# A change to a kernel

A Trainium2 kernel in Tile for eight cores. Each change is traced through the code before it is run; then its result is given, and at the end why.

## The inputs

From the reference program:

~~~python
kernel_name = 'mk_conv_attn_hybrid_d2_conv_nhwc128_r2_903b48'
~~~

The reference program's inputs, by name, type and shape, before any split over the cores:

~~~text
x: bfloat16 [16, 32, 32, 64]
L0_conv_gn_scale: bfloat16 [64]
L0_conv_gn_bias: bfloat16 [64]
L0_conv_wq: bfloat16 [64, 64]
L0_conv_bq: bfloat16 [64]
L0_conv_wk: bfloat16 [64, 64]
L0_conv_bk: bfloat16 [64]
L0_conv_wv: bfloat16 [64, 64]
L0_conv_bv: bfloat16 [64]
L0_conv_wo: bfloat16 [64, 64]
L0_conv_bo: bfloat16 [64]
L1_attn_Wq: bfloat16 [64, 64]
L1_attn_Wk: bfloat16 [64, 64]
L1_attn_Wv: bfloat16 [64, 64]
L1_ffn_gate_w: bfloat16 [32, 64]
L1_ffn_gate_b: bfloat16 [32]
L1_ffn_weight1: bfloat16 [32, 65, 256]
L1_ffn_weight2: bfloat16 [32, 257, 64]
~~~

## The kernel

This version passes the check below.

~~~python
import heapq
import numpy as np
import ml_dtypes
from contextlib import ExitStack
from concourse import mybir, bass
from concourse.libnrt import PhysicalAddress, get_dma_mask_from_physical, logical_to_physical_core_id
A = mybir.AluOpType
F = mybir.ActivationFunctionType
E = mybir.EngineType
AX = mybir.AxisListType.X
BF = mybir.dt.bfloat16
F32 = mybir.dt.float32
I32 = mybir.dt.int32
BIG = 1e30
LATER = 3000.0
FIRST = 30000.0
POST = ("ggga", "ggga", "xxxa", "vvva", "ggga", "xgga", "xdxa", "smvb")
def input_shard_spec():
    return {"x": (("core_a", "core_b", "hbm"), None, None, None)}
def constants():
    i, k = np.arange(128)[:, None], np.arange(128)[None, :]
    parts = [
        ("ident", np.eye(128)),
        ("grp", np.where(i // 4 == k // 4, 1.0 / 4096, 0.0)),
        ("trim", np.where(i <= k, 0.0, -BIG)),
        ("ones", np.ones((128, 128))),
        ("fold", np.where(i % 64 == np.arange(64)[None, :], 1.0, 0.0)),
        ("par", np.where(i // 64 == np.arange(32)[None, :] % 2, 1.0, 0.0)),
        ("fold32", np.where(i % 32 == np.arange(32)[None, :], 1.0, 0.0)),
        ("cen", np.concatenate([np.eye(128, 64) - 1.0 / 64, np.full((128, 1), 1.0 / 64)], axis=1)),
    ]
    at, rng = 0, {}
    for n, a in parts:
        rng[n] = (at, at + a.shape[1])
        at += a.shape[1]
    return np.concatenate([a for _, a in parts], axis=1).astype(ml_dtypes.bfloat16), rng
class Root:
    def __init__(self, shape, make, tag=None, bufs=0, psum=False, at=0.0):
        self.shape, self.make, self.tag, self.bufs, self.psum, self.at = shape, make, tag, bufs, psum, at
        self.tile, self.log, self.left, self.free = None, [], 0, 0.0
        self.log_ops, self.open, self.f32, self.by = set(), False, False, None
    def __getitem__(self, idx):
        return Ref(self, idx if isinstance(idx, tuple) else (idx,))
    def get(self):
        if self.tile is None:
            self.tile = self.make()
        return self.tile
class Ref:
    def __init__(self, root, idx, chain=()):
        self.root, self.idx, self.chain = root, idx, chain
        box, size = [], 1
        for d, n in enumerate(root.shape):
            i = idx[d] if d < len(idx) else slice(None)
            r = range(n)[i] if isinstance(i, slice) else range(i, i + 1)
            box.append((min(r), max(r) + 1))
            size *= len(r) if d else 1
        self.box, self.size = ([(0, n) for n in root.shape] if root.psum else box), size
    def _with(self, *c):
        return Ref(self.root, self.idx, self.chain + (c,))
    def __getitem__(self, idx):
        return self._with("__getitem__", (idx,), {})
    def __getattr__(self, name):
        if name not in ("rearrange", "unsqueeze", "to_broadcast", "bitcast"):
            raise AttributeError(name)
        return lambda *a, **k: self._with(name, a, k)
    def get(self):
        x = self.root.get()[self.idx]
        for name, a, k in self.chain:
            x = getattr(x, name)(*a, **k)
        return x
class Op:
    def __lt__(self, other):
        return self.n < other.n
    def __init__(self, n, engs, method, args, kw):
        self.n, self.engs, self.method, self.args, self.kw = n, engs, method, args, kw
        self.deps, self.users, self.roots = {}, [], []
class Plan:
    LAT = {("PE", "PE"): 0.0, ("DVE", "DVE"): 127.0, ("ACT", "ACT"): 143.0, ("POOL", "POOL"): 100.0, ("POOL", "DVE"): 80.0, ("ACT", "DVE"): 142.0}
    WARM, warm = 230.0, None
    def __init__(self, engines):
        self.engines, self.ops, self.direct, self.clock, self.tags, self.boost, self.phase = engines, [], False, {}, {}, 0.0, 0
    def __getattr__(self, name):
        raise AttributeError(name)
    def engine(self, name):
        plan = self
        class Proxy:
            def __getattr__(self, method):
                return lambda *a, **k: plan.call(name, method, a, k)
        return Proxy()
    def cost(self, eng, method, writes, reads, kw):
        n = max([r.size for r in writes + reads])
        out = writes[0]
        if eng == "PE":
            cols = (kw_or(reads, 1).size if method == "matmul" else 128)
            f32 = reads[0].root.f32
            return max(27.0, cols / 1.94) * (4 if f32 else 1) + (100 if f32 else 0)
        if eng == "ACT":
            ptr = sum(isinstance(kw.get(k), Ref) for k in ("bias", "scale", "accum_out"))
            return 52 + 0.833 * n + 93 * ptr + (42 if n < 8 else 0)
        if eng == "DVE":
            if method == "bn_stats":
                return 135.0
            if method == "bn_aggr":
                return 75.0
            if method == "memset":
                return 10 + n * (0.26 if not out.root.f32 else 0.52)
            half = not out.root.f32 and all(not r.root.f32 for r in reads) and method in ("tensor_copy", "tensor_tensor")
            if method == "scalar_tensor_tensor" or (method == "tensor_scalar" and isinstance(kw.get("scalar2"), Ref)):
                return 60 + 1.29 * out.size
            m = out.size if method in ("tensor_copy", "tensor_tensor", "tensor_scalar", "memset") else n
            return 64 + m * (0.52 if half else 1.05)
        if method == "memset":
            return 30 + n * 0.9
        if kw.get("op") == A.pow:
            return 983.0
        if method == "tensor_copy":
            return 60 + 1.1 * n
        return 80 + 2.3 * out.size
    def call(self, eng, method, args, kw):
        engs = eng.split("|")
        if self.direct:
            return self.emit("DVE" if engs[0] == "POOL" else engs[0], method, args, kw)
        op = Op(len(self.ops), engs, method, args, kw)
        pos = [a for a in args if isinstance(a, Ref)]
        named = {k: x for k, x in kw.items() if isinstance(x, Ref)}
        writes = [named[k] for k in ("out", "accum_out") if k in named]
        if not writes:
            writes, pos = pos[:1], pos[1:]
        reads = pos + [x for k, x in named.items() if k not in ("out", "accum_out")]
        op.durs = {e: 1283.0 if method == "preload_act_table_set" else self.cost(e, method, writes, reads, kw) for e in engs}
        op.at, op.boost, op.crit, op.phase = 0.0, self.boost, False, self.phase
        for refs, wr in ((reads, False), (writes, True)):
            for r in refs:
                root = r.root
                op.at = max(op.at, root.at)
                if op not in root.log_ops:
                    root.log_ops.add(op)
                    root.left += 1
                    op.roots.append(root)
                for other, box, w in root.log:
                    if other is not op and (w or wr) and all(a < d and c < b for (a, b), (c, d) in zip(box, r.box)):
                        self.dep(op, other)
        for refs, wr in ((reads, False), (writes, True)):
            for r in refs:
                r.root.log.append((op, r.box, wr))
        self.ops.append(op)
        return op
    def emit(self, eng, method, args, kw):
        f = lambda x: x.get() if isinstance(x, Ref) else x
        if eng == "ACT" and method == "tensor_copy":
            method = "copy"
        return getattr(self.engines[eng], method)(*[f(a) for a in args], **{k: f(x) for k, x in kw.items()})
    def dep(self, op, other, lat=None):
        if other not in op.deps:
            other.users.append(op)
            op.deps[other] = lat
    def lat(self, a, b):
        return self.LAT.get((a, b), 195.0 if a == "PE" else 180.0)
    def start(self, op, e):
        start = max([self.clock.get(e, 0.0), op.at] + [d.end + (self.lat(d.eng, e) if l is None else l) for d, l in op.deps.items()])
        for root in op.roots:
            if root.psum and root.by not in (None, e):
                start = max(start, root.free + self.lat(root.by, e))
            if root.tag and not root.open:
                used = self.tags.setdefault(root.tag, [])
                if root.tag == "psum_m" and any(d not in root.log_ops and not hasattr(d, "end") for o in root.log_ops if o.engs == ["PE"] for d in o.deps):
                    return None
                if len(used) >= root.bufs:
                    old = used[-root.bufs]
                    if old.left:
                        return None
                    start = max(start, old.free + 60.0)
        return start
    def issue(self, phase):
        busy = self.clock
        for op in reversed(self.ops):
            op.level = min(op.durs.values()) + max([150.0 + u.level if op.deps is not None and u.deps[op] is None else u.deps[op] + u.level
                                                    for u in op.users if hasattr(u, "level")], default=0.0)
        ops = [op for op in self.ops if op.phase == phase]
        waiting = {op: sum(not hasattr(d, "end") for d in op.deps) for op in ops}
        ready = {e: [op for op in ops if e in op.engs and waiting[op] == 0] for e in self.engines}
        exps = sum(op.crit for op in ops)
        left = len(ops)
        while left:
            best = None
            for e, lst in ready.items():
                cand = [(st, -op.level - op.boost, op) for op in lst for st in (self.start(op, e),) if st is not None]
                if not cand:
                    continue
                first, _, lead = min(cand)
                slack = max(40.0, min(160.0, 0.3 * lead.durs[e]))
                start, _, op = min((c for c in cand if c[0] <= first + slack), key=lambda c: c[1:])
                if best is None or start < best[0]:
                    best = (start, op, e)
            if best is None:
                raise RuntimeError("no instruction can start")
            start, op, e = best
            if len(op.engs) > 1:
                def finish(e2):
                    st = self.start(op, e2)
                    queue = sum(o.durs[e2] for o in ready[e2] if o is not op and o.level + o.boost > op.level + op.boost and len(o.engs) == 1)
                    return st + op.durs[e2] + 1.0 * queue
                e = min(op.engs, key=finish)
                start = self.start(op, e)
            op.eng = e
            if e == "PE" and self.warm:
                for _ in range(int((start - busy.get(e, 400.0) - 60.0) // self.WARM)):
                    self.warm()
            op.end = start + op.durs[e]
            busy[e] = op.end
            exps -= op.crit
            for root in op.roots:
                if root.tag and not root.open:
                    root.open = True
                    self.tags.setdefault(root.tag, []).append(root)
                root.left -= 1
                root.free, root.by = max(root.free, op.end), e
            for e2 in op.engs:
                ready[e2].remove(op)
            for u in op.users:
                if u in waiting:
                    waiting[u] -= 1
                    if waiting[u] == 0:
                        for e2 in u.engs:
                            ready[e2].append(u)
            self.emit(e, op.method, op.args, op.kw)
            left -= 1
        self.ops = [op for op in self.ops if op.phase != phase]
def kw_or(reads, i):
    return reads[i] if len(reads) > i else reads[-1]
def kernel(tc, ins, outs):
    nc = tc.nc
    plan = Plan({"DVE": nc.vector, "ACT": nc.scalar, "POOL": nc.gpsimd, "PE": nc.tensor})
    v, s, g, t, vg, va, vga = [plan.engine(n) for n in ("DVE", "ACT", "POOL", "PE", "DVE|POOL", "DVE|ACT", "DVE|POOL|ACT")]
    x = ins["x"].rearrange("b h w c -> b (h w) c")
    out = outs[0].rearrange("b h w c -> b (h w) c")
    cnp, crng = constants()
    ncst = cnp.shape[1]
    c_dram = nc.inline_tensor(cnp, name="consts")
    with ExitStack() as ctx:
        cp = ctx.enter_context(tc.sbuf_pool(name="consts", bufs=1))
        wp = ctx.enter_context(tc.sbuf_pool(name="work", bufs=1))
        pp = ctx.enter_context(tc.sbuf_pool(name="probs", bufs=12))
        ps_s = ctx.enter_context(tc.psum_pool(name="ps_s", bufs=3))
        ps_w = ctx.enter_context(tc.psum_pool(name="ps_w", bufs=1))
        ps_o = ctx.enter_context(tc.psum_pool(name="ps_o", bufs=2))
        ps_m = ctx.enter_context(tc.psum_pool(name="ps_m", bufs=2))
        dp = ctx.enter_context(tc.tile_pool(name="dr", bufs=1, space=bass.MemoryType.DRAM))
        def root(shape, dt, make, **k):
            r = Root(shape, make, **k)
            r.f32 = dt == F32
            return r
        def sb(shape, dt, name, at=0.0):
            tile = cp.tile(shape, dt, name=name)
            return root(shape, dt, lambda: tile, at=at)
        def work(shape, dt, name, bufs=2):
            return root(shape, dt, lambda: wp.tile(shape, dt, name=name, tag=name, bufs=bufs), tag=name, bufs=bufs)
        def psum(tag, shape, dt, name):
            pool = {"s": ps_s, "o": ps_o, "m": ps_m}[tag]
            return root(shape, dt, lambda: pool.tile(shape, dt, name=name, tag=tag), tag="psum_" + tag, bufs=3 if tag == "s" else 2, psum=True)
        order = ctx.enter_context(ExitStack())
        order.enter_context(tc.manual_schedule())
        nc.scalar.preload_act_table_set("natural_log_exp_and_others")
        zeros = cp.tile([128, 256], BF, name="zeros")
        idle = ps_w.tile([128, 256], F32, name="idle")
        nc.vector.memset(zeros[:], 0.0)
        plan.warm = lambda: nc.tensor.matmul(idle[:], zeros[:, 0:128], zeros[:], start=True, stop=True)
        xt = sb([128, 8, 130], BF, "xt", at=4400.0)
        cst = sb([128, 256], BF, "cst", at=4900.0)
        cst2 = sb([128, ncst - 256], BF, "cst2", at=6300.0)
        wqkv = sb([64, 3, 64], BF, "wqkv", at=5200.0)
        wo = sb([128, 64], BF, "wo", at=5700.0)
        vecs = sb([128, 4], BF, "vecs", at=5400.0)
        bo2 = sb([128, 64], BF, "bo2", at=6500.0)
        w1 = sb([64, 3, 64], BF, "w1", at=13500.0)
        gw = sb([32, 64], BF, "gw", at=13500.0)
        fw1 = sb([128, 16, 256], BF, "fw1", at=14000.0)
        fw2 = sb([128, 2, 32, 64], BF, "fw2", at=19500.0)
        fb1 = sb([32, 256], BF, "fb1", at=15500.0)
        fb2 = sb([32, 2, 64], BF, "fb2", at=15500.0)
        nc.sync.dma_start(out=xt[:, :, 0:64].get(), in_=x[0].rearrange("(j p) c -> p j c", p=128))
        nc.scalar.dma_start(out=cst[:].get(), in_=c_dram[:, 0:256])
        nc.sync.dma_start(out=xt[:, :, 64:128].get(), in_=x[1].rearrange("(j p) c -> p j c", p=128))
        nc.scalar.dma_start(out=wqkv[:, 0].get(), in_=ins["L0_conv_wq"][:, :])
        nc.scalar.dma_start(out=wqkv[:, 1].get(), in_=ins["L0_conv_wk"][:, :])
        for i, n in enumerate(("L0_conv_gn_scale", "L0_conv_gn_bias")):
            nc.gpsimd.dma_start(out=vecs[:, i:i + 1].get(), in_=ins[n].rearrange("(o c) -> o c", o=1).to_broadcast([2, 64]))
        for i, n in enumerate(("L0_conv_bq", "L0_conv_bv")):
            nc.gpsimd.dma_start(out=vecs[:, 2 + i:3 + i].get(), in_=ins[n].rearrange("(o c) -> o c", o=1).to_broadcast([2, 64]))
        nc.sync.dma_start(out=wqkv[:, 2].get(), in_=ins["L0_conv_wv"][:, :])
        for h in range(2):
            nc.sync.dma_start(out=wo[64 * h:64 * h + 64].get(), in_=ins["L0_conv_wo"][:, :])
        nc.vector.memset(bo2[:].get(), 0.0)
        for h in range(2):
            nc.scalar.dma_start(out=bo2[64 * h:64 * h + 1].get(), in_=ins["L0_conv_bo"].rearrange("(o c) -> o c", o=1))
        nc.sync.dma_start(out=cst2[:].get(), in_=c_dram[:, 256:])
        for i, n in enumerate(("L1_attn_Wq", "L1_attn_Wk", "L1_attn_Wv")):
            nc.sync.dma_start(out=w1[:, i].get(), in_=ins[n][:, :])
        nc.sync.dma_start(out=gw[:].get(), in_=ins["L1_ffn_gate_w"][:, :])
        fwin = ins["L1_ffn_weight1"].rearrange("(a two) d h -> two d a h", two=2)
        nc.sync.dma_start(out=fb1[:].get(), in_=ins["L1_ffn_weight1"][:, 64, :])
        nc.sync.dma_start(out=fb2[:].get(), in_=ins["L1_ffn_weight2"][:, 256:257, :].to_broadcast([32, 2, 64]))
        for h in range(2):
            nc.sync.dma_start(out=fw1[64 * h:64 * h + 64].get(), in_=fwin[h, 0:64])
        for h in range(2):
            nc.sync.dma_start(out=fw2[:, h].get(), in_=ins["L1_ffn_weight2"][:, 128 * h:128 * h + 128, :].rearrange("e d o -> d e o"))
        def cc_(n):
            a, b = crng[n]
            return cst[:, a:b] if b <= 256 else cst2[:, a - 256:b - 256]
        ident, grp, trim, ones = cc_("ident"), cc_("grp"), cc_("trim"), cc_("ones")
        fold, par, fold32, cen = cc_("fold"), cc_("par"), cc_("fold32"), cc_("cen")
        v.memset(xt[:, :, 128:129], 1.0)
        eps6, eps5 = sb([128, 1], F32, "eps6"), sb([128, 1], F32, "eps5")
        v.memset(eps6[:], 1e-6)
        v.memset(eps5[:], 1e-5)
        gbd, wbd = sb([128, 128], BF, "gbd"), sb([128, 128], BF, "wbd")
        v.memset(gbd[:], 0.0)
        v.memset(wbd[:], 0.0)
        U = sb([128, 1024], BF, "U")
        xT = [sb([128, 1024], BF, f"xT{b}") for b in range(2)]
        for b in range(2):
            v.memset(xT[b][64 * (1 - b):64 * (1 - b) + 64, :], 0.0)
        V0 = [sb([128, 8, 65], BF, f"V0{b}") for b in range(2)]
        T1 = [sb([128, 1024], BF, f"T1{b}") for b in range(2)]
        U1 = [sb([128, 1024], BF, f"U1{b}") for b in range(2)]
        V1 = [sb([128, 8, 66], BF, f"V1{b}") for b in range(2)]
        T2 = [sb([128, 1024], BF, f"T2{b}") for b in range(2)]
        y1 = [sb([128, 8, 64], F32, f"y1{b}") for b in range(2)]
        yc1 = [sb([128, 8, 64], F32, f"yc1{b}") for b in range(2)]
        ag1 = [sb([128, 8, 2], F32, f"ag1{b}") for b in range(2)]
        yc2 = [sb([128, 8, 64], F32, f"yc2{b}") for b in range(2)]
        y2 = [sb([128, 8, 64], F32, f"y2{b}") for b in range(2)]
        y2h = [sb([128, 2, 4, 64], BF, f"y2h{b}") for b in range(2)]
        tn1 = [sb([128, 8, 128], BF, f"tn1{b}") for b in range(2)]
        tn2 = [sb([128, 8, 2, 64], BF, f"tn2{b}") for b in range(2)]
        fin = [sb([128, 8, 64], BF, f"fin{b}") for b in range(2)]
        rls = sb([128, 8, 4], F32, "rls")
        m1, w1vT, gT4 = sb([128, 128], BF, "m1"), sb([128, 65], BF, "w1vT"), sb([128, 4, 128], BF, "gT4")
        for b in range(2):
            g.memset(V0[b][:, :, 64:65], 1.0)
            g.memset(V1[b][:, :, 65:66], 1.0)
        for tt in (m1, w1vT):
            g.memset(tt[:], 0.0)
        for b in range(2):
            g.memset(tn1[b][:, :, 64:128], 0.0)
        g.memset(gT4[:], 0.0)
        grpf = sb([128, 128], F32, "grpf")
        v.tensor_copy(out=grpf[:], in_=grp)
        gram = psum("m", [128, 129], F32, "gram")
        for j in range(8):
            t.matmul(gram[:], xt[:, j, 0:128], xt[:, j, 0:129], start=j == 0, stop=j == 7)
        wT = sb([64, 3, 2, 64], BF, "wT")
        me = work([128, 2], F32, "me", 1)
        junk = work([128, 128], F32, "junk", 1)
        late = [[], []]
        def xt_half(h):
            p = psum("s", [128, 512], BF, "xTp")
            for i in range(4):
                t.transpose(p[:, 128 * i:128 * i + 128], xt[:, 4 * h + i, 0:128], ident)
            late[h].append(s.copy(out=xT[0][0:64, 512 * h:512 * h + 512], in_=p[0:64, :]))
            late[h].append(s.copy(out=xT[1][64:128, 512 * h:512 * h + 512], in_=p[64:128, :]))
        xt_half(0)
        v.tensor_copy(out=me[:, 0:1], in_=gram[:, 128:129])
        v.scalar_tensor_tensor(out=junk[:], in0=gram[:, 0:128], scalar=1.0, in1=ident, op0=A.mult, op1=A.mult, accum_out=me[:, 1:2])
        pw = psum("o", [64, 3, 64], BF, "p_wT")
        for i in range(3):
            t.transpose(pw[:, i], wqkv[:, i], ident[0:64, 0:64])
        gp = psum("m", [128, 2], F32, "gp")
        t.matmul(gp[:], grpf[:], me[:], start=True, stop=True)
        xt_half(1)
        v.tensor_copy(out=wT[:], in_=pw[:].unsqueeze(2).to_broadcast([64, 3, 2, 64]))
        wqT, wkT, wvT = [wT[:, i].rearrange("d a c -> d (a c)") for i in range(3)]
        gm = work([128, 2], F32, "gm", 1)
        v.tensor_copy(out=gm[:], in_=gp[:])
        pg = psum("o", [128, 2, 64], F32, "p_g")
        t.matmul(pg[:, 0], wqT, wT[:, 1, 0], start=True, stop=True)
        t.matmul(pg[:, 1], wvT, wo[0:64, :], start=True, stop=True)
        nvar = work([128, 1], F32, "nvar", 1)
        v.scalar_tensor_tensor(out=nvar[:], in0=gm[:, 0:1], scalar=gm[:, 0:1], in1=gm[:, 1:2], op0=A.mult, op1=A.subtract)
        v.tensor_scalar(out=nvar[:], in0=nvar[:], scalar1=0.0, scalar2=None, op0=A.min)
        rs = work([128, 1], F32, "rs", 1)
        s.activation(out=rs[:], in_=nvar[:], func=F.Ln, bias=eps6[:], scale=-1.0)
        first = s.activation(out=rs[:], in_=rs[:], func=F.Exp, scale=-0.5)
        for op in late[1]:
            op.deps.pop(first, None)
            plan.dep(op, first, 0.0)
        for r in (slice(0, 64), slice(64, 128)):
            v.tensor_scalar(out=gbd[r, r], in0=pg[r, 0], scalar1=0.125, scalar2=None, op0=A.mult)
        nbq = sb([64, 1], BF, "nbq")
        v.tensor_scalar(out=nbq[:], in0=vecs[0:64, 2:3], scalar1=-0.125, scalar2=None, op0=A.mult)
        Av, nB = sb([128, 1], F32, "Av"), sb([128, 1], BF, "nB")
        v.tensor_tensor(out=Av[:], in0=vecs[:, 0:1], in1=rs[:], op=A.mult)
        v.scalar_tensor_tensor(out=nB[:], in0=gm[:, 0:1], scalar=Av[:], in1=vecs[:, 1:2], op0=A.mult, op1=A.subtract)
        gs = sb([128, 128], BF, "gs")
        first = v.tensor_scalar(out=gs[:], in0=gbd[:], scalar1=Av[:], scalar2=None, op0=A.mult)
        pb = psum("m", [128, 1], F32, "p_b")
        t.matmul(pb[:], wkT, nbq[:], start=True, stop=False)
        t.matmul(pb[:], gbd[:], nB[:], start=False, stop=True)
        biasA = sb([128, 1], F32, "biasA")
        v.scalar_tensor_tensor(out=biasA[:], in0=pb[:], scalar=-1.0, in1=Av[:], op0=A.mult, op1=A.mult)
        for h in range(2):
            hc = slice(512 * h, 512 * h + 512)
            up = psum("m" if h == 0 else "o", [128, 512], F32, "up")
            for b in range(2):
                t.matmul(up[:], gs[:], xT[b][:, hc], start=b == 0, stop=b == 1)
            if h == 0:
                s.activation(out=U[:, hc], in_=up[:], func=F.Identity, scale=Av[:], bias=biasA[:])
            else:
                v.tensor_scalar(out=U[:, hc], in0=up[:], scalar1=Av[:], scalar2=biasA[:], op0=A.mult, op1=A.add)
        for r in (slice(0, 64), slice(64, 128)):
            v.tensor_copy(out=wbd[r, r], in_=pg[r, 1])
        rv = sb([128, 128], BF, "rv")
        v.tensor_scalar(out=rv[:], in0=wbd[:], scalar1=Av[:], scalar2=None, op0=A.mult)
        bw = work([128, 128], BF, "bw", 1)
        for h in range(2):
            r = slice(64 * h, 64 * h + 64)
            rx = slice(64 - 64 * h, 128 - 64 * h)
            op = v.scalar_tensor_tensor(out=bw[r, rx], in0=wo[r], scalar=vecs[r, 3:4], in1=bo2[r], op0=A.mult, op1=A.add)
            plan.dep(op, first, 0.0)
            v.tensor_scalar(out=bw[r, r], in0=wbd[r, r], scalar1=nB[r], scalar2=-1.0, op0=A.mult, op1=A.mult)
        for b in range(2):
            for h in range(2):
                vp = psum("m", [128, 4, 64], F32, "vp")
                for j in range(4):
                    t.matmul(vp[:, j], xT[b][:, 512 * h + 128 * j:512 * h + 128 * j + 128], rv[:, 64 * b:64 * b + 64], start=j == 0, stop=False, skip_group_check=True)
                t.matmul(vp[:], ones, bw[:, 64 * b:64 * b + 64].unsqueeze(1).to_broadcast([128, 4, 64]), start=False, stop=True, skip_group_check=True)
                v.tensor_copy(out=V0[b][:, 4 * h:4 * h + 4, 0:64], in_=vp[:])
        bT = sb([128, 3, 32], BF, "bT")
        p = psum("m", [64, 64], F32, "p_m1")
        t.matmul(p[:], w1[:, 0], w1[:, 1], start=True, stop=True)
        v.tensor_scalar(out=m1[0:64, 0:64], in0=p[:], scalar1=0.125, scalar2=None, op0=A.mult)
        p = psum("m", [64, 97], F32, "p_v1")
        t.matmul(p[:, 0:65], w1[:, 2], cen[0:64, :], start=True, stop=True)
        t.matmul(p[:, 65:97], gw[:], ident[0:32, 0:32], start=True, stop=True)
        v.tensor_copy(out=w1vT[0:64, :], in_=p[:, 0:65])
        for q in range(4):
            v.tensor_copy(out=gT4[0:64, q, 32 * q:32 * q + 32], in_=p[:, 65:97])
        p = psum("m", [128, 3, 32], BF, "p_bT")
        for h in range(2):
            t.transpose(p[:, h], fb1[:, 128 * h:128 * h + 128], ident[0:32, 0:32])
        t.transpose(p[:, 2], fb2[:].rearrange("e a o -> e (a o)"), ident[0:32, 0:32])
        v.tensor_copy(out=bT[:], in_=p[:])
        onef = sb([128, 128], F32, "onef")
        g.memset(onef[:], 1.0)
        nhalf = sb([128, 4], F32, "nhalf")
        g.memset(nhalf[:], -0.5)
        def rowmax(K, Uq, h, causal):
            nm = work([2, 512], BF, "nmrow", 2)
            for i in range(4):
                j = 4 * h + i
                w = 128 * (j + 1) if causal else 1024
                mx = work([128, 3], F32, "mx", 2)
                for c, k0 in enumerate(range(0, w, 512)):
                    sp = psum("s", [128, 512], F32, "sp")
                    kw = min(512, w - k0)
                    dg = causal and k0 + kw == w
                    t.matmul(sp[:, 0:kw], Uq[:, 128 * j:128 * j + 128], K[:, k0:k0 + kw], start=True, stop=not dg, skip_group_check=True)
                    if dg:
                        t.matmul(sp[:, kw - 128:kw], trim, ident, start=False, stop=True, skip_group_check=True)
                    v.tensor_reduce(out=mx[:, c:c + 1], in_=sp[:, 0:kw], op=A.max, axis=AX)
                if w > 512:
                    v.tensor_tensor(out=mx[:, 0:1], in0=mx[:, 0:1], in1=mx[:, 1:2], op=A.max)
                hl = work([128, 2], BF, "hl", 2)
                v.tensor_scalar(out=hl[:, 0:1], in0=mx[:, 0:1], scalar1=-1.0, scalar2=None, op0=A.mult)
                v.scalar_tensor_tensor(out=hl[:, 1:2], in0=mx[:, 0:1], scalar=-1.0, in1=hl[:, 0:1], op0=A.mult, op1=A.subtract)
                p = psum("m", [2, 128], BF, "p_hl")
                t.transpose(p[:], hl[:], ident)
                v.tensor_copy(out=nm[:, 128 * i:128 * i + 128], in_=p[:])
            return nm
        def halves(order, guard):
            todo = []
            for n, (K, Uq, V, h, causal, tail) in enumerate(order):
                dg = 4 * h if causal else 99
                if not causal:
                    groups = [[(i, 0)] for i in range(8)]
                else:
                    groups = [[(i, 0)] for i in range(dg)]
                    groups += [[(dg, 0)], [(dg + 1, 128), (dg + 3, 384)], [(dg + 2, 256)]]
                for gi, gr in enumerate(groups):
                    todo.append((n, gr, gi == 0, gi == len(groups) - 1, dg))
            state = {}
            def scores(wk):
                n, gr, first, _, dg = wk
                K, Uq, V, h, causal, tail = order[n]
                if first and guard:
                    state[n, "nm"] = rowmax(K, Uq, h, causal)
                sp = psum("s", [128, 512], F32, "sp")
                off, place = 0, []
                for kb, q0 in gr:
                    w = 512 - q0
                    diag = kb >= dg
                    t.matmul(sp[:, off:off + w], K[:, 128 * kb:128 * kb + 128], Uq[:, 512 * h + q0:512 * h + 512],
                             start=off % 512 == 0, stop=not (diag or guard), skip_group_check=True)
                    if guard:
                        t.matmul(sp[:, off:off + w], ones[0:2, :], state[n, "nm"][:, q0:512], start=False, stop=not diag, skip_group_check=True)
                    if diag:
                        t.matmul(sp[:, off:off + 128], ident, trim, start=False, stop=True, skip_group_check=True)
                    place.append((kb, q0, off, w))
                    off += w
                return sp, place, off
            last_exp = last_s = None
            for wk in todo:
                at = len(plan.ops)
                sp, place, width = scores(wk)
                if not plan.direct:
                    mine = [o for o in plan.ops[at:] if sp in o.roots]
                    if last_s is not None:
                        plan.dep(mine[0], last_s)
                    last_s = mine[-1]
                n, gr, first, lastg, dg = wk
                K, Uq, V, h, causal, tail = order[n]
                pt = root([128, 512], BF, lambda: pp.tile([128, 512], BF, name="pt", tag="pt"), tag="pt", bufs=12)
                op = s.activation(out=pt[:, 0:width], in_=sp[:, 0:width], func=F.Exp)
                if last_exp is not None and not plan.direct:
                    plan.dep(op, last_exp, 0.0)
                if not plan.direct:
                    op.crit = True
                last_exp = op
                if first:
                    state[n] = psum("o", [128, 4, 66 if causal else 65], F32, "o")
                o = state[n]
                for pi, (kb, q0, o0, w) in enumerate(place):
                    for c in range(w // 128):
                        j = q0 // 128 + c
                        lastk = (dg + 2 if j == 3 else dg + j) if causal else 7
                        t.matmul(o[:, j], pt[:, o0 + 128 * c:o0 + 128 * c + 128], V[:, kb, :],
                                 start=first and pi == 0 and j == 0, stop=kb == lastk, skip_group_check=True)
                if lastg:
                    tail(o)
        def norm_scale(ss, slot, scale):
            rr = work([128, 4], F32, "lrr", 4)
            if POST[slot][3] == "g" and not plan.direct:
                g.tensor_scalar(out=rr[:], in0=ss, scalar1=scale, scalar2=1e-5, op0=A.mult, op1=A.add)
                g.tensor_tensor(out=rr[:], in0=rr[:], in1=nhalf[:], op=A.pow)
            else:
                boost, plan.boost = plan.boost, 1000000.0 if POST[slot][3] == "a" else plan.boost
                s.activation(out=rr[:], in_=ss, func=F.Ln, bias=eps5[:], scale=scale)
                s.activation(out=rr[:], in_=rr[:], func=F.Exp, scale=-0.5)
                plan.boost = boost
            return rr
        def to_T(tnz, h, T):
            p = psum("m", [128, 512], BF, "p_tT")
            for i in range(4):
                t.transpose(p[:, 128 * i:128 * i + 128], tnz[:, 4 * h + i], ident)
            va.tensor_copy(out=T[:, 512 * h:512 * h + 512], in_=p[:])
        def centered_norm(o, slot, h, b):
            hs = slice(4 * h, 4 * h + 4)
            rl = rls[:, slot]
            yc, mode = yc2[b], POST[slot]
            v.reciprocal(out=rl, in_=o[:, :, 65])
            if mode[0] == "s":
                for i in range(4):
                    v.scalar_tensor_tensor(out=yc[:, 4 * h + i], in0=o[:, i, 0:64], scalar=rl[:, i:i + 1], in1=yc1[b][:, 4 * h + i], op0=A.mult, op1=A.add)
            else:
                v.tensor_tensor(out=yc[:, hs], in0=o[:, :, 0:64], in1=rl.unsqueeze(2).to_broadcast([128, 4, 64]), op=A.mult)
                {"g": g, "v": v, "x": vg}[mode[0]].tensor_tensor(out=yc[:, hs], in0=yc[:, hs], in1=yc1[b][:, hs], op=A.add)
            mean = work([128, 4], F32, "lmean", 4)
            ss = work([128, 4], F32, "lss", 4)
            sq = work([128, 4, 64], F32, "lsq", 4)
            if mode[1] in "gvx":
                {"g": g, "v": v, "x": vg}[mode[1]].tensor_tensor(out=sq[:], in0=yc[:, hs], in1=yc[:, hs], op=A.mult)
                v.tensor_reduce(out=ss[:], in_=sq[:], op=A.add, axis=AX)
            else:
                for i in range(4):
                    yi = yc[:, 4 * h + i]
                    if i in {"d": (), "m": (0, 1), "n": (0, 1, 2), "a": (0, 1, 2, 3)}[mode[1]]:
                        s.activation(out=sq[:, i], in_=yi, func=F.Square, accum_out=ss[:, i:i + 1])
                    else:
                        v.scalar_tensor_tensor(out=sq[:, i], in0=yi, scalar=1.0, in1=yi, op0=A.mult, op1=A.mult, accum_out=ss[:, i:i + 1])
            v.tensor_tensor(out=mean[:], in0=o[:, :, 64], in1=rl, op=A.mult)
            rr = norm_scale(ss[:], slot, 1.0 / 64)
            {"g": g, "v": v, "x": vg}[mode[2]].tensor_tensor(out=tn1[b][:, hs, 0:64], in0=yc[:, hs], in1=rr[:].unsqueeze(2).to_broadcast([128, 4, 64]), op=A.mult)
            to_T(tn1[b], h, T2[b])
            g.tensor_copy(out=tn2[b][:, hs], in_=tn1[b][:, hs, 0:64].unsqueeze(2).to_broadcast([128, 4, 2, 64]))
            g.tensor_tensor(out=mean[:], in0=mean[:], in1=ag1[b][:, hs, 0], op=A.add)
            g.tensor_tensor(out=y2[b][:, hs], in0=yc[:, hs], in1=mean[:].unsqueeze(2).to_broadcast([128, 4, 64]), op=A.add)
            if h == 1:
                g.tensor_copy(out=y2h[b][:, 0], in_=y2[b][:, hs])
                g.tensor_tensor(out=y2h[b][:, 1], in0=y2[b][:, hs], in1=y2h[b][:, 0], op=A.subtract)
        def residual_norm(o, slot, h, xin, yout, ag, yc, tnz, T):
            hs = slice(4 * h, 4 * h + 4)
            ag, yc = ag[:, hs], yc[:, hs]
            rl = rls[:, slot]
            v.reciprocal(out=rl, in_=o[:, :, 64])
            v.tensor_tensor(out=yout[:, hs], in0=o[:, :, 0:64], in1=rl.unsqueeze(2).to_broadcast([128, 4, 64]), op=A.mult)
            e1, e2, e3 = [{"g": g, "v": v, "x": vg}[c] for c in POST[slot][:3]]
            e1.tensor_tensor(out=yout[:, hs], in0=yout[:, hs], in1=xin(hs), op=A.add)
            stt = work([128, 4, 6], F32, "lst", 4)
            for i in range(4):
                v.bn_stats(out=stt[:, i], in_=yout[:, 4 * h + i])
            for i in range(4):
                v.bn_aggr(out=ag[:, i], in_=stt[:, i])
            rr = norm_scale(ag[:, :, 1], slot, 1.0)
            e2.tensor_tensor(out=yc, in0=yout[:, hs], in1=ag[:, :, 0].unsqueeze(2).to_broadcast([128, 4, 64]), op=A.subtract)
            e3.tensor_tensor(out=tnz[:, hs, 0:64], in0=yc, in1=rr[:].unsqueeze(2).to_broadcast([128, 4, 64]), op=A.mult)
            to_T(tnz, h, T)
        def l0_tail(b, h):
            def f(o):
                residual_norm(o, 2 * b + h, h, lambda i: xt[:, i, 64 * b:64 * b + 64], y1[b], ag1[b], yc1[b], tn1[b], T1[b])
                hc = slice(512 * h, 512 * h + 512)
                p = psum("m", [128, 512], F32, "p_u1")
                t.matmul(p[:], m1[:], T1[b][:, hc], start=True, stop=True)
                va.tensor_copy(out=U1[b][:, hc], in_=p[:])
                p = psum("m", [128, 4, 65], F32, "p_vv")
                for i in range(4):
                    j = 4 * h + i
                    t.matmul(p[:, i], T1[b][:, 128 * j:128 * j + 128], w1vT[:], start=True, stop=True)
                va.tensor_copy(out=V1[b][:, 4 * h:4 * h + 4, 0:65], in_=p[:])
            return f
        def l1_tail(b, h):
            return lambda o: centered_norm(o, 4 + 2 * b + h, h, b)
        def ftile(shape, dt, name):
            return work(shape, dt, name, 2)
        counts = sb([128, 34], F32, "counts")
        want = sb([1, 34], F32, "want")
        flag = sb([1, 1], I32, "flag")
        g.memset(want[:, 0:2], 256.0)
        g.memset(want[:, 2:34], 128.0)
        mm_ = [sb([128, 256], BF, f"mm{b}") for b in range(2)]
        pooled_ = [sb([128, 32], BF, f"pooled{b}") for b in range(2)]
        table = [None]
        hg_ = [sb([128, 2, 32], BF, f"hg{b}") for b in range(2)]
        oe_ = [sb([128, 64], BF, f"oe{b}") for b in range(2)]
        maskz_ = [sb([128, 32], F32, f"maskz{b}") for b in range(2)]
        exact, exps = [False], []
        def check():
            lo, hi = ftile([128, 32], F32, "lo"), ftile([128, 32], F32, "hi")
            rl = rls[:].rearrange("p a b -> p (a b)")
            g.tensor_scalar(out=lo[:], in0=rl, scalar1=1e-20, scalar2=None, op0=A.is_ge)
            g.tensor_scalar(out=hi[:], in0=rl, scalar1=1e20, scalar2=None, op0=A.is_le)
            g.tensor_tensor(out=counts[:, 2:34], in0=lo[:], in1=hi[:], op=A.mult)
            p = psum("o", [1, 34], F32, "p_flag")
            t.matmul(p[:], onef[:, 0:1], counts[:], start=True, stop=True)
            ok, good = ftile([1, 34], F32, "ok"), ftile([1, 1], F32, "good")
            v.scalar_tensor_tensor(out=ok[:], in0=p[:], scalar=1.0, in1=want[:], op0=A.mult, op1=A.is_equal, accum_out=good[:])
            v.tensor_scalar(out=flag[:], in0=good[:], scalar1=33.5, scalar2=None, op0=A.is_lt)
        psums = [lambda shape, dt, name: psum("s", shape, dt, name), lambda shape, dt, name: psum("m", shape, dt, name)]
        def ffn_select(b):
            ps = psums[b]
            pl = ps([128, 256], F32, "p_lg")
            for q in range(4):
                t.matmul(pl[:], gT4[:, q], T2[b][:, 256 * q:256 * q + 256], start=q == 0, stop=q == 3)
            pl2 = pl
            if not plan.direct:
                pl2 = ps([128, 256], F32, "p_lg2")
                for q in range(4):
                    t.matmul(pl2[:], gT4[:, q], T2[b][:, 256 * q:256 * q + 256], start=q == 0, stop=q == 3)
            m8 = ftile([128, 8], F32, "m8")
            v.max(out=m8[:], in_=pl[:])
            cand = ftile([32, 4, 8], F32, "cand")
            for q in range(4):
                vg.tensor_copy(out=cand[:, q], in_=m8[32 * q:32 * q + 32, :])
            top = ftile([32, 8], F32, "top")
            v.max(out=top[:], in_=cand[:].rearrange("p a b -> p (a b)"))
            vm = ftile([128, 2], F32, "vm")
            for q in range(4):
                vg.tensor_copy(out=vm[32 * q:32 * q + 32, :], in_=top[:, 0:8:7])
            nm = ftile([128, 1], F32, "nm")
            v.tensor_scalar(out=nm[:], in0=vm[:, 0:1], scalar1=-1.0, scalar2=None, op0=A.mult)
            sel = ftile([128, 256], BF, "sel")
            if not exact[0]:
                v.tensor_scalar(out=sel[:], in0=pl[:], scalar1=vm[:, 1:2], scalar2=0.0, op0=A.is_ge, op1=A.add, accum_out=counts[:, b:b + 1])
            else:
                lg = ftile([32, 1024], F32, "lg")
                for h in range(2):
                    p = ps([32, 512], F32, "p_lg32")
                    t.matmul(p[:], gT4[:, 0, 0:32], T2[b][:, 512 * h:512 * h + 512], start=True, stop=True)
                    v.tensor_copy(out=lg[:, 512 * h:512 * h + 512], in_=p[:])
                v.max(out=top[:], in_=lg[:])
                v.match_replace(out=lg[:], in_to_replace=top[:], in_values=lg[:], imm_value=BIG)
                for q in range(4):
                    v.tensor_scalar(out=sel[32 * q:32 * q + 32, :], in0=lg[:, 256 * q:256 * q + 256], scalar1=0.1 * BIG, scalar2=None, op0=A.is_ge)
            pe = ftile([128, 256], BF, "pe")
            z = ftile([128, 1], F32, "z")
            last = s.activation(out=pe[:], in_=pl2[:], func=F.Exp, bias=nm[:], accum_out=z[:])
            if not plan.direct:
                exps.append(last)
            mm = mm_[b]
            v.tensor_tensor(out=mm[:], in0=sel[:], in1=pe[:], op=A.mult)
            zd = ftile([128, 32], F32, "zd")
            v.tensor_scalar(out=zd[:], in0=fold32, scalar1=z[:], scalar2=None, op0=A.mult)
            return mm, zd
        def ffn_hidden(b, mm, zd):
            ps = psums[b]
            pm = ps([128, 2, 128], F32, "p_mT")
            for jj in range(2):
                t.matmul(pm[:, jj], mm[:, 128 * jj:128 * jj + 128], ident, start=True, stop=True)
            mT = ftile([128, 2, 128], BF, "mT")
            va.tensor_copy(out=mT[:], in_=pm[:])
            pz = ps([128, 32], F32, "p_z")
            t.matmul(pz[:], onef[:], zd[:], start=True, stop=True)
            zi = ftile([128, 32], F32, "zi")
            v.reciprocal(out=zi[:], in_=pz[:])
            maskz = maskz_[b]
            v.tensor_tensor(out=maskz[:], in0=zi[:], in1=par, op=A.mult)
            po = ps([128, 32], F32, "p_pool")
            for j in range(8):
                t.matmul(po[:], tn2[b][:, j].rearrange("p a c -> p (a c)"), mT[:, j % 2, 32 * (j // 2):32 * (j // 2) + 32], start=j == 0, stop=j == 7)
            pooled = pooled_[b]
            v.tensor_tensor(out=pooled[:], in0=po[:], in1=maskz[:], op=A.mult)
            return pooled, maskz
        def ffn_expand(b, pooled):
            ps = psums[b]
            ph = ps([128, 2, 32], F32, "p_h")
            for a in range(16):
                for h in range(2):
                    t.matmul(ph[:, h, 2 * a:2 * a + 2], fw1[:, a, 128 * h:128 * h + 128], pooled[:, 2 * a:2 * a + 2],
                             start=a == 0 and h == 0, stop=False, skip_group_check=True)
            t.matmul(ph[:].rearrange("p h e -> p (h e)"), ident, bT[:, 0:2].rearrange("p h e -> p (h e)"), start=False, stop=True, skip_group_check=True)
            return ph
        def ffn_gelu(b, ph):
            op = s.activation(out=hg_[b][:], in_=ph[:], func=F.Gelu)
            if not plan.direct:
                plan.dep(op, table[0], 0.0)
        def ffn_out(b):
            ps = psums[b]
            hg = hg_[b]
            p2 = ps([128, 32], F32, "p_o2")
            for a in range(16):
                for h in range(2):
                    t.matmul(p2[:, 2 * a:2 * a + 2], fw2[:, h, 2 * a:2 * a + 2, :].rearrange("p e o -> p (e o)"), hg[:, h, 2 * a:2 * a + 2],
                             start=a == 0 and h == 0, stop=False, skip_group_check=True)
            t.matmul(p2[:], ident, bT[:, 2], start=False, stop=True, skip_group_check=True)
            return p2
        def ffn_scatter(b, mm, maskz, p2):
            ps = psums[b]
            o2 = ftile([128, 32], BF, "o2")
            v.tensor_tensor(out=o2[:], in0=p2[:], in1=maskz[:], op=A.mult)
            p3 = ps([128, 64], F32, "p_o3")
            for q in range(4):
                last = t.matmul(p3[32 * q:32 * q + 32, :], o2[:], fold, start=True, stop=True, skip_group_check=True)
            va.tensor_copy(out=oe_[b][:], in_=p3[:])
            for q in range(4):
                p4 = psum("o", [128, 2, 64], F32, "p_sc") if q < 2 else ps([128, 2, 64], F32, "p_sc")
                r = slice(32 * q, 32 * q + 32)
                qs = slice(2 * q, 2 * q + 2)
                if q >= 2:
                    for i in range(2):
                        op = t.matmul(p4[:], ident, y2h[b][:, i, 2 * q - 4:2 * q - 2], start=i == 0, stop=False, skip_group_check=True)
                        if not plan.direct:
                            plan.dep(op, last, 0.0)
                for jj in range(2):
                    t.matmul(p4[:, jj], mm[r, 128 * jj:128 * jj + 128], oe_[b][r, :], start=q < 2, stop=True, skip_group_check=True)
                if q >= 2:
                    s.copy(out=fin[b][:, qs], in_=p4[:])
                else:
                    v.tensor_tensor(out=fin[b][:, qs], in0=p4[:], in1=y2[b][:, qs], op=A.add)
        def L0(b, h):
            return (xT[b], U, V0[b], h, False, l0_tail(b, h))
        def L1(b, h):
            return (T1[b], U1[b], V1[b], h, True, l1_tail(b, h))
        gat = dp.tile([2, 8, 1024, 64], BF, name="gat")
        with tc.collective(replica_groups=[list(range(8))], shared_outs=[gat[:]], sems=2) as cc:
            def own(b):
                nc.scalar.dma_start(out=out[b].rearrange("(j p) c -> p j c", p=128), in_=fin[b][:].get())
            def send(b):
                for arm in tc.SwitchCoreId([E.Pool, E.SP]):
                    lgc = arm.logical
                    rank = lgc % 8
                    base = lgc % 128 - rank
                    phys = lambda r: logical_to_physical_core_id(base + r, arm.node_id_4)
                    dst = phys(0)
                    pa = PhysicalAddress.from_phys(dst)
                    if rank == 0:
                        if b == 0:
                            cc.wait_entry_barrier(synchronizes=[gat[:]])
                        n = sum(get_dma_mask_from_physical(phys(r), dst).bit_count() for r in range(1, 8))
                        cc.wait_inc(cc.sems[b], n, acquire=[gat[b]])
                        nc.sync.dma_start(out=out.rearrange("(r two) (k y) c -> two r k (y c)", two=2, k=64)[b, 1:8],
                                          in_=gat[b, 1:8].rearrange("r (k y) c -> r k (y c)", k=64))
                    else:
                        cc.remote_dma(gat[b, rank].rearrange("(j p) c -> p j c", p=128), fin[b][:].get(), remote_sem=cc.sems[b],
                                      pid=pa.pnc, routing_id=pa.rid, dma_engine_mask=get_dma_mask_from_physical(arm.pa.phys, dst))
            seq = [L0(0, 0), L0(0, 1), L0(1, 0), L0(1, 1), L1(0, 0), L1(0, 1), L1(1, 0), L1(1, 1)]
            halves(seq, False)
            mm, hid, p2 = [], [], []
            for b in range(2):
                plan.boost = FIRST * (1 - b)
                mm.append(ffn_select(b))
            plan.boost = 0.0
            check()
            table[0] = s.preload_act_table_set("gelu_and_others")
            for op in exps:
                plan.dep(table[0], op, 0.0)
            for b in range(2):
                plan.boost = LATER * (1 - b)
                hid.append(ffn_hidden(b, *mm[b]))
                plan.phase = b
                ffn_gelu(b, ffn_expand(b, hid[b][0]))
                p2.append(ffn_out(b))
            plan.phase = 1
            for b in range(2):
                plan.boost = FIRST * (1 - b)
                ffn_scatter(b, mm[b][0], hid[b][1], p2[b])
            plan.boost = 0.0
            plan.issue(0)
            redo = nc.values_load(flag[:].get(), engines=[E.PE, E.DVE, E.Activation, E.Pool, E.SP], min_val=0, max_val=1)
            with tc.If(redo == 0) as safe:
                cc.rebase()
                plan.issue(1)
                for b in range(2):
                    own(b)
                for b in range(2):
                    send(b)
            with safe.Else():
                cc.rebase()
                plan.direct, exact[0] = True, True
                halves(seq, True)
                for b in range(2):
                    sel = ffn_select(b)
                    ffn_gelu(b, ffn_expand(b, ffn_hidden(b, *sel)[0]))
                    ffn_scatter(b, sel[0], hid[b][1], ffn_out(b))
                for b in range(2):
                    own(b)
                for b in range(2):
                    send(b)
            order.close()
~~~

## The check

Each version is built for the chip and then run in the instruction-level simulator with its race detector on. The run must end, and the outputs must be finite and agree with the reference within bounds. A version can fail by a data race, a semaphore race, a deadlock, NaN or inf, wrong values, a read of memory that it has not written, or a refusal by the build. The simulator fills memory that was never written with NaN and refuses most reads of bytes that still belong to an earlier tile. Tile gives a tile its slot at its first write; tiles of one tag take their slots in the order in which the code first writes them, while other ready work may be reordered; a deadlock over slots is found when the kernel is built. The race detector takes semaphore waits and drains, with what follows from them, as order. Queue order serves between TensorE's matmuls and transposes, except in the row-tile case below; on another engine it does not order a compute instruction's write after an earlier compute instruction's read, whatever the distance. It also counts as data races, when nothing orders them, two engines on one PSUM bank and 32-partition quadrant, reads included; two matmuls from different row tiles of one tiling mode into one bank and quadrant; and two Pool instructions in which different Q7 cores both read or both write the same 16 partitions, the cores being counted from each operand's start partition. A wait on an engine's compute instruction covers its earlier compute instructions. Most reads of SBUF or PSUM bytes last written under another tensor's name are refused, padding included.

## Change 1, to the kernel above

~~~diff
--- before.py
+++ after.py
@@ -13,8 +13,9 @@
 I32 = mybir.dt.int32
 BIG = 1e30
 LATER = 3000.0
+TAIL = 5000.0
 FIRST = 30000.0
-POST = ("ggga", "ggga", "xxxa", "vvva", "ggga", "xgga", "xdxa", "smvb")
+POST = ("ggga", "ggga", "xxxa", "vvva", "ggga", "xgga", "xdxg", "smvb")
 def input_shard_spec():
     return {"x": (("core_a", "core_b", "hbm"), None, None, None)}
 def constants():
@@ -330,6 +331,7 @@
         ag1 = [sb([128, 8, 2], F32, f"ag1{b}") for b in range(2)]
         yc2 = [sb([128, 8, 64], F32, f"yc2{b}") for b in range(2)]
         y2 = [sb([128, 8, 64], F32, f"y2{b}") for b in range(2)]
+        mean2 = [sb([128, 8], F32, f"mean2{b}") for b in range(2)]
         y2h = [sb([128, 2, 4, 64], BF, f"y2h{b}") for b in range(2)]
         tn1 = [sb([128, 8, 128], BF, f"tn1{b}") for b in range(2)]
         tn2 = [sb([128, 8, 2, 64], BF, f"tn2{b}") for b in range(2)]
@@ -545,6 +547,7 @@
             va.tensor_copy(out=T[:, 512 * h:512 * h + 512], in_=p[:])
         def centered_norm(o, slot, h, b):
             hs = slice(4 * h, 4 * h + 4)
+            plan.boost = TAIL * (1 - b)
             rl = rls[:, slot]
             yc, mode = yc2[b], POST[slot]
             v.reciprocal(out=rl, in_=o[:, :, 65])
@@ -554,7 +557,7 @@
             else:
                 v.tensor_tensor(out=yc[:, hs], in0=o[:, :, 0:64], in1=rl.unsqueeze(2).to_broadcast([128, 4, 64]), op=A.mult)
                 {"g": g, "v": v, "x": vg}[mode[0]].tensor_tensor(out=yc[:, hs], in0=yc[:, hs], in1=yc1[b][:, hs], op=A.add)
-            mean = work([128, 4], F32, "lmean", 4)
+            mean = mean2[b][:, hs]
             ss = work([128, 4], F32, "lss", 4)
             sq = work([128, 4, 64], F32, "lsq", 4)
             if mode[1] in "gvx":
@@ -567,16 +570,21 @@
                         s.activation(out=sq[:, i], in_=yi, func=F.Square, accum_out=ss[:, i:i + 1])
                     else:
                         v.scalar_tensor_tensor(out=sq[:, i], in0=yi, scalar=1.0, in1=yi, op0=A.mult, op1=A.mult, accum_out=ss[:, i:i + 1])
-            v.tensor_tensor(out=mean[:], in0=o[:, :, 64], in1=rl, op=A.mult)
+            v.tensor_tensor(out=mean, in0=o[:, :, 64], in1=rl, op=A.mult)
             rr = norm_scale(ss[:], slot, 1.0 / 64)
             {"g": g, "v": v, "x": vg}[mode[2]].tensor_tensor(out=tn1[b][:, hs, 0:64], in0=yc[:, hs], in1=rr[:].unsqueeze(2).to_broadcast([128, 4, 64]), op=A.mult)
             to_T(tn1[b], h, T2[b])
             g.tensor_copy(out=tn2[b][:, hs], in_=tn1[b][:, hs, 0:64].unsqueeze(2).to_broadcast([128, 4, 2, 64]))
-            g.tensor_tensor(out=mean[:], in0=mean[:], in1=ag1[b][:, hs, 0], op=A.add)
-            g.tensor_tensor(out=y2[b][:, hs], in0=yc[:, hs], in1=mean[:].unsqueeze(2).to_broadcast([128, 4, 64]), op=A.add)
-            if h == 1:
-                g.tensor_copy(out=y2h[b][:, 0], in_=y2[b][:, hs])
-                g.tensor_tensor(out=y2h[b][:, 1], in0=y2[b][:, hs], in1=y2h[b][:, 0], op=A.subtract)
+            plan.boost = 0.0
+        def residual(b):
+            for h in (1, 0):
+                hs = slice(4 * h, 4 * h + 4)
+                mean = mean2[b][:, hs]
+                g.tensor_tensor(out=mean, in0=mean, in1=ag1[b][:, hs, 0], op=A.add)
+                g.tensor_tensor(out=y2[b][:, hs], in0=yc2[b][:, hs], in1=mean.unsqueeze(2).to_broadcast([128, 4, 64]), op=A.add)
+                if h == 1:
+                    g.tensor_copy(out=y2h[b][:, 0], in_=y2[b][:, hs])
+                    g.tensor_tensor(out=y2h[b][:, 1], in0=y2[b][:, hs], in1=y2h[b][:, 0], op=A.subtract)
         def residual_norm(o, slot, h, xin, yout, ag, yc, tnz, T):
             hs = slice(4 * h, 4 * h + 4)
             ag, yc = ag[:, hs], yc[:, hs]
@@ -626,9 +634,11 @@
         def check():
             lo, hi = ftile([128, 32], F32, "lo"), ftile([128, 32], F32, "hi")
             rl = rls[:].rearrange("p a b -> p (a b)")
+            boost, plan.boost = plan.boost, FIRST
             g.tensor_scalar(out=lo[:], in0=rl, scalar1=1e-20, scalar2=None, op0=A.is_ge)
             g.tensor_scalar(out=hi[:], in0=rl, scalar1=1e20, scalar2=None, op0=A.is_le)
             g.tensor_tensor(out=counts[:, 2:34], in0=lo[:], in1=hi[:], op=A.mult)
+            plan.boost = boost
             p = psum("o", [1, 34], F32, "p_flag")
             t.matmul(p[:], onef[:, 0:1], counts[:], start=True, stop=True)
             ok, good = ftile([1, 34], F32, "ok"), ftile([1, 1], F32, "good")
@@ -777,6 +787,10 @@
             for b in range(2):
                 plan.boost = FIRST * (1 - b)
                 mm.append(ffn_select(b))
+            plan.boost = -FIRST
+            at = len(plan.ops)
+            residual(0)
+            plan.dep(plan.ops[at], exps[0], 0.0)
             plan.boost = 0.0
             check()
             table[0] = s.preload_act_table_set("gelu_and_others")
@@ -789,6 +803,7 @@
                 ffn_gelu(b, ffn_expand(b, hid[b][0]))
                 p2.append(ffn_out(b))
             plan.phase = 1
+            residual(1)
             for b in range(2):
                 plan.boost = FIRST * (1 - b)
                 ffn_scatter(b, mm[b][0], hid[b][1], p2[b])
@@ -807,6 +822,7 @@
                 plan.direct, exact[0] = True, True
                 halves(seq, True)
                 for b in range(2):
+                    residual(b)
                     sel = ffn_select(b)
                     ffn_gelu(b, ffn_expand(b, ffn_hidden(b, *sel)[0]))
                     ffn_scatter(b, sel[0], hid[b][1], ffn_out(b))
~~~

### Trace

1. Hunks in order.
 - Constants: `TAIL = 5000.0`; `POST[6]` goes from `"xdxa"` to `"xdxg"`.
 - `mean2`: two resident [128, 8] fp32 tiles, 32 bytes a partition each, before padding.
 - `centered_norm`: sets `plan.boost`, takes `mean = mean2[b][:, hs]` instead of tag `lmean` (four slots), and loses its last Pool lines.
 - New `residual(b)`: holds those Pool lines, h = 1 then 0, on `mean2`, `ag1`, `yc2`, `y2`, `y2h`.
 - `check`: boosts three Pool operations.
 - Main body: `residual(0)` follows both selects, with boost -30000 and one planner edge from `exps[0]`; `residual(1)` follows `plan.phase = 1`.
 - Else: `residual(b)` opens each trip.

2. Slot 6 arithmetic. In `norm_scale`, `POST[slot][3] == "g" and not plan.direct` is now true for slot 6 (b=1, h=0). Before, the fourth letters were a and b only, so this branch is newly live. It issues `g.tensor_scalar(out=rr[:], in0=ss, scalar1=scale, scalar2=1e-5, op0=A.mult, op1=A.add)`, then `g.tensor_tensor(out=rr[:], in0=rr[:], in1=nhalf[:], op=A.pow)`. With scale 1/64 this gives (ss/64 + 1e-5)^-0.5, the same quantity as Ln with bias `eps5`, then Exp with scale -0.5. `ss` is a sum of squares, so the base is at least 1e-5 and pow returns no NaN.

3. Are those operands legal and written? `ss`, `rr` and `nhalf` are SBUF [128, 4] fp32, so Pool touches no PSUM, which the Trainium skill forbids for that engine. `g.memset(nhalf[:], -0.5)` writes all four columns at setup. The Trainium skill does not say whether Pool accepts pow. The planner carries a cost for it, `if kw.get("op") == A.pow: return 983.0`, which suggests Pool use but proves nothing. The builder's answer stays a residual risk.

4. Else form of slot 6: `plan.direct` is true there, so the Ln/Exp branch runs, and no pow is sent to DVE by the rewrite of "POOL" to "DVE". That rewrite also moves `residual` to DVE, where its adds, subtract and copies are ordinary SBUF operations.

5. `mean2` written before read? `v.tensor_tensor(out=mean, in0=o[:, :, 64], in1=rl, op=A.mult)` writes columns 0:4 for h=0 and 4:8 for h=1. Slots 4 and 5 fill `mean2[0]`; slots 6 and 7 fill `mean2[1]`. `residual(0)` is planned after `halves(seq, False)` returns, hence after all four tails. Its h=1 trip reads columns 4:8, adds `ag1[0][:, 4:8, 0]`, and writes `y2[0][:, 4:8]`; h=0 does columns 0:4. Every column has a writer under its own name.

6. Does `mean` still behave as an operand? `mean2[b][:, hs]` is a `Ref`; `mean.unsqueeze(2)` goes through `__getattr__`, which lists `unsqueeze`. The box is [0,128) by [4h, 4h+4), so `call` finds the write-read overlap with the tail and records the edge. Sizes are 4 against 4, and [128,4,1] broadcast to [128,4,64]. Tile sees real accesses on the emitted instructions and makes the semaphores; the DVE write to Pool read is covered.

7. Is moving the residual late safe for its sources? `yc2[b]`, `ag1[b]` and `mean2[b]` are resident tiles with bufs=1. After slot 7, no planned operation rewrites `yc2` or `ag1`. In the Else, `halves(seq, True)` rewrites them first, and `residual(b)` follows in program order. The in-place add on `mean2` happens once per execution: for b=0 once in phase 0, and again in Else only after `centered_norm` has overwritten it. There is no double addition.

8. Could the phases trap an operation? `residual(0)` carries `plan.phase` 0; its inputs are phase 0. At `plan.phase = 1`, `residual(1)` enters phase 1; its users are only in `ffn_scatter(1)`, also phase 1. In phase 0, does anything read `y2` or `y2h`? `ffn_select` reads `T2`, `ffn_hidden` reads `tn2`, `ffn_expand` and `ffn_out` read weights. None of these does, and `residual(0)` reads only the `y2[0]` and `y2h[0]` that it writes itself, so no phase-0 operation waits on phase 1. Inside the If, `plan.issue(1)` emits the residual, then `own` and `send`.

9. Scatter for b=1: q=0,1 use `v.tensor_tensor(... in1=y2[b][:, qs] ...)`, columns 0:4 from h=0; q=2,3 use `y2h[b][:, i, 2*q-4:2*q-2]`, indices 0:2 and 2:4 from h=1. Both are planned after `residual(1)`, so edges exist. The `psum_m` test in `start` returns None until outside dependencies of the root's matmuls are issued. For `p_sc` these now include Pool operations of phase 1, which hold no PSUM slot, so they can always start.

10. New planner edge: `plan.dep(plan.ops[at], exps[0], 0.0)`, with `at` taken before `residual(0)`, so `ops[at]` is its first add. `exps[0]` is the b=0 Exp, which needs `nm` and `pl2` and not `y2`. The edge runs from an earlier to a later operation and closes no cycle. Numeric latency 0.0 takes the `u.deps[op] + u.level` arm.

11. Slots under changed priorities: `pl` and `pl2` of b=0 hold two of three "s" slots, and are released by max, `sel` and Exp, none needing a further PSUM tile. For b=1 both "m" slots open only once all `T2[1]` writers are issued, so `to_T` no longer needs "m". `lss` and `lrr` have four slots for eight tails, and each is freed by SBUF work. `RuntimeError("no instruction can start")` finds no route here.

12. Pool neighbours: the residual operations start at partition 0 over 128 partitions, as do the pow pair and `tn2` copy, so core k keeps partitions 16k on both sides. The `vg.tensor_copy` of `m8[32 * q:32 * q + 32, :]` may be placed on Pool more often now that Pool is less busy. For q=1, cores 0 and 1 read partitions 32-63, which cores 2 and 3 read in a neighbouring 128-partition operation. The check's Pool clause could bite if such a pair is unordered. Which engine gets each copy hangs on `finish` values that cannot be completed by hand, so this remains possible, not shown.

13. ACT tables: slot 7 still uses Ln/Exp; its result reaches `exps[1]` through `T2[1]`, and `table[0]` depends on both exps. In the planned pass the Gelu load therefore stays after every Exp and Ln.

14. Weighing: no certain fault is found. The riskiest new access is the phase-1 read of `mean2[1]`, closed by the tail's write `v.tensor_tensor(out=mean, ...)` in phase 0. Remaining doubts are the Pool placement of step 12, then pow on Pool. The forecast is that the version passes; a failure would most likely be a Pool race.

Verdict before the run: it passes the check (chance of passing: 79 in 100).

### Result

The version passed the check.

## Why change 1 passed

A near version deadlocked:

~~~text
concourse.bass_interp.DeadlockException: Deadlock detected!
Tile lmean_3604 (needed by I-3605, InstTensorTensor from kernel.py::153) is waiting for a slot of tag 'lmean' (without tag= or offset=, a tile's tag is its name) of pool 'work' (bufs=4); all of that tag's slots are held by lmean_1052, lmean_3356, lmean_3505, lmean_952.
If the tiles on a line above must be live at the same time, raise bufs= for their tag or give some of them another tag.
Core 0, ins I-3609, InstTensorTensor from kernel.py::153 deadlocked waiting for instruction I-3605, InstTensorTensor from kernel.py::153 to start in instruction I-3609
[cut]
~~~

From that version to this one (the hunks that bear on the fault; 2 others are left out):

~~~diff
--- before.py
+++ after.py
@@ -557,5 +558,5 @@
                 v.tensor_tensor(out=yc[:, hs], in0=o[:, :, 0:64], in1=rl.unsqueeze(2).to_broadcast([128, 4, 64]), op=A.mult)
                 {"g": g, "v": v, "x": vg}[mode[0]].tensor_tensor(out=yc[:, hs], in0=yc[:, hs], in1=yc1[b][:, hs], op=A.add)
-            mean = work([128, 4], F32, "lmean", 4)
+            mean = mean2[b][:, hs]
             ss = work([128, 4], F32, "lss", 4)
             sq = work([128, 4, 64], F32, "lsq", 4)
@@ -576,11 +577,10 @@
             g.tensor_copy(out=tn2[b][:, hs], in_=tn1[b][:, hs, 0:64].unsqueeze(2).to_broadcast([128, 4, 2, 64]))
             plan.boost = 0.0
-            means[b][h] = mean
-        means = [[None, None], [None, None]]
         def residual(b):
             for h in (1, 0):
-                hs, mean = slice(4 * h, 4 * h + 4), means[b][h]
-                g.tensor_tensor(out=mean[:], in0=mean[:], in1=ag1[b][:, hs, 0], op=A.add)
-                g.tensor_tensor(out=y2[b][:, hs], in0=yc2[b][:, hs], in1=mean[:].unsqueeze(2).to_broadcast([128, 4, 64]), op=A.add)
+                hs = slice(4 * h, 4 * h + 4)
+                mean = mean2[b][:, hs]
+                g.tensor_tensor(out=mean, in0=mean, in1=ag1[b][:, hs, 0], op=A.add)
+                g.tensor_tensor(out=y2[b][:, hs], in0=yc2[b][:, hs], in1=mean.unsqueeze(2).to_broadcast([128, 4, 64]), op=A.add)
                 if h == 1:
                     g.tensor_copy(out=y2h[b][:, 0], in_=y2[b][:, hs])
~~~

The risky place is the lifetime of `mean`. The change moves its last reader from `centered_norm` into `residual(b)`, and `residual(1)` is planned after `plan.phase = 1`, so it is emitted inside the If arm. In the Else, `halves(seq, True)` runs all four `centered_norm` tails before the first `residual(b)`.

The near version kept `mean = work([128, 4], F32, "lmean", 4)` and passed the tiles on through `means[b][h]`. Its message says `lmean_3604` waits while `lmean_952`, `lmean_1052`, `lmean_3356` and `lmean_3505` hold all four slots. Likely 952 and 1052 are the b=1 tiles of the planned pass, whose last reader stands in the If arm, and 3356, 3505 and 3604 are the first three tails of the Else. On that reading two old tiles plus four new ones need six slots, and the releasing `residual(b)` comes only after the fourth tail. The message does not name the arms.

`mean = mean2[b][:, hs]` takes the value out of that tag: each `mean2` tile is resident, with disjoint columns for h, so no slot is awaited. The rule, that tiles of one tag share `bufs` slots, comes from the message. In the earlier kernel the readers stood inside `centered_norm`, so each `lmean` tile ended in its own tail.

The trace in hindsight. The forecast was right. Steps 5 and 7 decided it: `mean2` is resident and every column is written before `residual` reads it. The trace never asked what a rotating `lmean` would have done across the If and Else, so the removed risk was not named.

Step 11 is false in "`lss` and `lrr` have four slots for eight tails": per path, `lrr` serves eight tails, but `lss` is made only in `centered_norm` and serves four.

Step 12's "now that Pool is less busy" was a guess; slot 6's pow pair was added to Pool. The pass settles its doubt about racing Pool copies for this schedule, and step 3's doubt whether build and simulator accept pow on Pool. It settles neither for the chip, since the check runs in the simulator.

To carry over. When a tile's last reader is moved later, past other tiles of its tag or into one arm of an If, count the tiles of that tag live at once on each path, the Else included, against `bufs`, or check that the value now has a resident tile.
